# Quantised three-set convolution with residual, normalisations and a recurrent sigmoid layer

A Trainium2 kernel in raw Bass, and a series of changes to it. Each change is traced through the code, then its result is given.

The kernel has two phases, each one block in which every engine runs its own instruction stream and explicit semaphores carry the ordering between engines. Phase 1 walks 64 slabs of [128, 1024]: the sync engine loads `x`, PE transposes tiles and runs the convolution as fp16 high and low part matmuls into four PSUM banks, and the scalar and vector engines normalise, round, clip and sum the three sets into `mem`. The results leave through `t_buf` and `wx_buf` to DRAM scratch, and some semaphores start with a credit so that early waits pass. Phase 2 turns the batch statistics into `scale` and `shift` and runs a recurrence of matmul, vector add and sigmoid, while GpSimd adds `y_w` to `t_w` and the sync engine stores through a ring of four windows. A comparison of start and end states sets `again`, which decides whether further sweeps run.

## The inputs

The reference program's inputs, by name, type and shape:

~~~text
x: float32 [16, 128, 64, 64]
L0_conv_g_pos: float32 [3, 128, 128, 3, 3]
L0_conv_g_neg: float32 [3, 128, 128, 3, 3]
L0_conv_bias: float32 [128]
L0_conv_input_factor: float32 []
L0_conv_output_factor: float32 []
L0_ffn_W: float32 [128, 128]
L0_ffn_V: float32 [128, 128]
L0_ffn_gamma: float32 [128]
L0_ffn_beta: float32 [128]
~~~

## The kernel

This version passes the check below. Parts that the changes do not touch are left out, as marked.

~~~python
import concourse.bass as bass
from concourse import mybir
from contextlib import ExitStack
IMAGES, CH, SIDE = 16, 128, 64
SLABS_PER_IMAGE = 4
SLABS = IMAGES * SLABS_PER_IMAGE
SLAB = 1024
TILE = 512
K = 32
W_SLAB = SLAB // K
KP = K + 2
SETS = 3
COMPS = 4
TAPS = 3
def metaformer(nc, x, g_pos, g_neg, bias, input_factor, output_factor, w_ffn_t, v_t, gamma, beta,
               t_dram, wx_dram, out):
    f32, f16, i32 = mybir.dt.float32, mybir.dt.float16, mybir.dt.int32
    stay = ExitStack()
    with stay:
        bn_sums = stay.enter_context(nc.sbuf_tensor("bn_sums", [CH, 2 * SLABS, 6], f32))
        gamma_col = stay.enter_context(nc.sbuf_tensor("gamma_col", [CH, 1], f32))
        beta_col = stay.enter_context(nc.sbuf_tensor("beta_col", [CH, 1], f32))
        phase1(nc, x, g_pos, g_neg, bias, input_factor, output_factor, w_ffn_t, gamma, beta,
               t_dram, wx_dram, bn_sums, gamma_col, beta_col)
        phase2(nc, v_t, t_dram, wx_dram, out, bn_sums, gamma_col, beta_col)
def phase1(nc, x, g_pos, g_neg, bias, input_factor, output_factor, w_ffn_t, gamma, beta,
           t_dram, wx_dram, bn_sums, gamma_col, beta_col):
    f32, f16, i32 = mybir.dt.float32, mybir.dt.float16, mybir.dt.int32
    ALU, ACT, AX = mybir.AluOpType, mybir.ActivationFunctionType, mybir.AxisListType
    SET_ORDER = [(2, 1.0), (0, 4.0), (1, 2.0)]
    COMP_ORDER = [1, 2, 0, 3]
    LEVELS, VMAX, CUBIC, CUR_SCALE, STEP, QMAX = 127.0, 0.6, 0.1, 0.01, 2.0 ** -8, 16.0
    QCLIP = QMAX / STEP
    FSCALE = 128.0
    GSCALE = 2.0 ** 14
    ROUND = 1.5 * 2.0 ** 23
    EPS_C, EPS_T = 1e-6, 1e-5
    GSLAB = SETS * TAPS * CH
    PAIRS = [(0, 15), (15, 32)]
    MAXQ = 17
    ctx = ExitStack()
    with ctx:
        def sb(name, shape, dt=f32):
            return ctx.enter_context(nc.sbuf_tensor(name, shape, dt))
        def sem(name):
            return ctx.enter_context(nc.semaphore(name))
# ... lines 47 to 52 left out
        H = sb("H", [CH, 2, 2, COMPS, 32, KP], f16)
        L = sb("L", [CH, 2, 2, COMPS, 32, KP], f16)
        Uh = sb("Uh", [CH, COMPS, SETS, TAPS, CH], f16)
        Ul = sb("Ul", [CH, COMPS, SETS, TAPS, CH], f16)
        m1s = sb("m1s", [CH, TILE])
        s_sum = sb("s_sum", [CH, TILE])
        s_dif = sb("s_dif", [CH, TILE])
        Y = sb("Y", [CH, SETS, 16, 2, K])
# ... lines 61 to 78 left out
        fac = sb("fac", [CH, 2])
        so_col = sb("so_col", [CH, 1])
        eps_col = sb("eps_col", [CH, 2])
        round_col = sb("round_col", [CH, SETS])
# ... lines 83 to 87 left out
        banks = [ctx.enter_context(nc.psum_tensor(f"bank{i}", [CH, TILE], f32)) for i in range(8)]
        conv_bank = banks[0:4]
        a_bank, ln_bank, wt_bank, wc_bank = banks[4:8]
        names = """x_loaded0 x_loaded1 x_loaded2 x_loaded3 consts_loaded g_loaded ident_zero ident_set cen_set
            xT_ready lnC_ready tT_ready wT_ready wC_ready conv_done
            m1_copied adc_rounded std_ready x_normed squared hi_ready stdT_ready w_normed wx_copied
            x_stats mv_ready rs_ready nm_ready clip_low clip_high dac_ready wide_ready lo_ready
            m2_used m0_used m3_used clipped summed scaled t_ready
            t_stats mvT_ready rsT_ready bn_ready diff_ready t_stored0 t_stored1 wx_stored0 wx_stored1
            zeroed dve_setup gmax_ready gall_ready wct_done wct_ready""".split()
        s = {n: sem(n) for n in names}
        x_loaded = [s[f"x_loaded{i}"] for i in range(4)]
        t_stored = [s["t_stored0"], s["t_stored1"]]
        wx_stored = [s["wx_stored0"], s["wx_stored1"]]
        CREDIT = {"t_stored0": 16, "t_stored1": 16, "wx_stored0": 16, "wx_stored1": 16, "t_stats": 2,
                  "wT_ready": 4, "wC_ready": 2, "w_normed": 2, "wx_copied": 2, "bn_ready": 4}
        H_f32 = H[:, :, :, :, :, :].rearrange("p a b c d e -> p (a b c d e)").bitcast(f32)
        L_f32 = L[:, :, :, :, :, :].rearrange("p a b c d e -> p (a b c d e)").bitcast(f32)
        g_neg_sb = H_f32[:, 0:TAPS * GSLAB]
        u_tmp = L_f32[:, 0:COMPS * GSLAB]
        graw = L_f32[:, COMPS * GSLAB:(COMPS + TAPS) * GSLAB]
        g_tap = [graw[:, y * GSLAB:(y + 1) * GSLAB] for y in range(TAPS)]
        block = ctx.enter_context(nc.Block())
        class Step:
            def __init__(self, g0, i=None):
                self.g0, self.i = g0, i
                self.conv = g0 >= 0 and (i is not None or g0 < SLABS)
                self.tail = g0 >= 1
                self.prep = i is not None or g0 + 5 < SLABS
                self.transform = g0 + 4 >= 0 and (i is not None or g0 + 4 < SLABS)
            def at(self, per, offset):
                n = per * self.g0 + offset
                return n if self.i is None else n + self.i * (8 * per)
            def wait(self, eng, name, per, offset, of=None):
                credit = CREDIT.get(name, 0)
                if per * self.g0 + offset + credit <= 0 or (self.i is None and per * self.g0 + offset <= 0):
                    return
                eng.wait_ge(s[name], self.at(per, offset + credit))
            def wait_ring(self, eng, name, slab_offset, ring, back):
                n = (self.g0 + slab_offset) // ring + 1 - back
                credit = CREDIT.get(name, 0)
                if self.i is None and n <= 0:
                    return
                count = 16 * n + credit
                eng.wait_ge(s[name], count if self.i is None else count + self.i * (16 * 8 // ring))
        LOOP0, LOOPS = 1, 7
        def run(eng, step):
# ... lines 135 to 141 left out
        def tile_cols(k):
            return slice(k * CH, (k + 1) * CH)
        def slab_of(st, dram, n):
            return dram[n] if st.i is None else dram[bass.ds(n, 1)].rearrange("a c n -> (a c) n")
        @block.sync
        def _(sp):
            sp.dma_start(graw, g_pos.rearrange("c y n -> c (y n)")).then_inc(s["g_loaded"], 16)
            sp.dma_start(g_neg_sb, g_neg.rearrange("c y n -> c (y n)")).then_inc(s["g_loaded"], 16)
            def load_x(slot, slab):
                sp.dma_start(x_buf[:, slot, :], x[slab]).then_inc(x_loaded[slot % 4], 16)
            for slab in range(4):
                load_x(slab, slab)
            sp.dma_start(bias_col[:, :], bias).then_inc(s["consts_loaded"], 16)
            sp.dma_start(gamma_col[:, :], gamma).then_inc(s["consts_loaded"], 16)
            sp.dma_start(beta_col[:, :], beta).then_inc(s["consts_loaded"], 16)
            sp.dma_start(fac[:, 0:1], input_factor).then_inc(s["consts_loaded"], 16)
            sp.dma_start(fac[:, 1:2], output_factor).then_inc(s["consts_loaded"], 16)
            sp.dma_start(w_sb[:, :], w_ffn_t).then_inc(s["consts_loaded"], 16)
            for slab in range(4, 8):
                sp.wait_ge(x_loaded[slab % 4], 16)
                load_x(slab, slab)
            def step(st):
                if not st.tail:
                    return
                prev = (st.g0 - 1) % 8
                slab = st.at(1, -1)
                st.wait(sp, "t_ready", 1, 0)
                sp.dma_start(slab_of(st, t_dram, slab),
                             t_buf[:, prev % 2, :]).then_inc(t_stored[prev % 2], 16)
                if st.g0 + 7 < SLABS or st.i is not None:
                    st.wait_ring(sp, f"x_loaded{prev % 4}", 3, 4, 0)
                    nxt = st.at(1, 7)
                    sp.dma_start(x_buf[:, prev, :], slab_of(st, x, nxt))\
                        .then_inc(x_loaded[prev % 4], 16)
                st.wait(sp, "wx_copied", 2, 0)
                sp.dma_start(slab_of(st, wx_dram, slab),
                             wx_buf[:, prev % 2, :]).then_inc(wx_stored[prev % 2], 16)
            run(sp, step)
            for par in range(2):
                sp.wait_ge(t_stored[par], 16 * (SLABS // 2) + CREDIT["t_stored0"])
                sp.wait_ge(wx_stored[par], 16 * (SLABS // 2) + CREDIT["wx_stored0"])
        @block.gpsimd
        def _(pool):
            for n, credit in CREDIT.items():
                pool.sem_inc(s[n], credit)
            nc.gpsimd.memset(ident[:, :], 0.0).then_inc(s["ident_zero"], 1)
            nc.gpsimd.memset(cen[:, :], -1.0 / CH).then_inc(s["ident_zero"], 1)
            pool.wait_ge(s["ident_zero"], 2)
            nc.gpsimd.affine_select(out=ident[:, :], in_=ident[:, :], compare_op=ALU.not_equal, fill=1.0, base=0,
                                    pattern=[[-1, CH]], channel_multiplier=1).then_inc(s["ident_set"], 1)
            nc.gpsimd.affine_select(out=cen[:, :], in_=cen[:, :], compare_op=ALU.not_equal, fill=1.0 - 1.0 / CH,
                                    base=0, pattern=[[-1, CH]], channel_multiplier=1).then_inc(s["cen_set"], 1)
            nc.gpsimd.memset(wide[:, :, :, :, :], 0.0).then_inc(s["zeroed"], 1)
            pool.wait_ge(s["gmax_ready"], 1)
            nc.gpsimd.partition_all_reduce(gall[:, :], gmax[:, :], CH, bass.bass_isa.ReduceOp.max).then_inc(s["gall_ready"], 1)
            def step(st):
                if not st.transform:
                    return
                part = (st.g0 + 4) % 4
                p, (q0, q1) = part // 2, PAIRS[part % 2]
                n = q1 - q0
                even, odd = wide[:, p, q0:q1, 0, :], wide[:, p, q0:q1, 1, :]
                even2, odd2 = wide[:, p, q0 + 1:q1 + 1, 0, :], wide[:, p, q0 + 1:q1 + 1, 1, :]
                st.wait(pool, "wide_ready", 1, 5)
                for c, (a, b, op) in enumerate([(even, even2, ALU.subtract), (odd, even2, ALU.add),
                                                (even2, odd, ALU.subtract), (odd, odd2, ALU.subtract)]):
                    st.wait(pool, "hi_ready", 4, 4 * 3 + c + 1)
                    st.wait(pool, "lo_ready", 4, 4 * 3 + c + 1)
                    nc.gpsimd.tensor_tensor(diff[:, c, 0:n, :], a, b, op).then_inc(s["diff_ready"], 1)
            run(pool, step)
        @block.scalar
        def _(act):
            act.wait_ge(s["dve_setup"], 1)
            def std(st, t, mean_var, dev, stats_sem, per, off, eps, done):
                st.wait(act, stats_sem, per, off)
                nc.scalar.activation(dev[:, t, :], mean_var[:, t, :, 1], ACT.Sqrt, bias=eps_col[:, eps:eps + 1])\
                    .then_inc(s[done], 1)
            def normalise(st, t):
                st.wait(act, "nm_ready", 2, 10 + t + 1)
                st.wait(act, "lnC_ready", 2, 10 + t - 1)
                for k in range(4):
                    last = nc.scalar.activation(xn[:, t, k, :], a_bank[:, tile_cols(k)], ACT.Identity,
                                                bias=nm_x[:, t, k:k + 1], scale=rs_x[:, t, k:k + 1])
                last.then_inc(s["x_normed"], 1)
            def copy_m1(st, i):
                st.wait(act, "conv_done", 12, 4 * i + 1)
                st.wait(act, "m2_used", 3, i)
                nc.scalar.activation(m1s[:, :], conv_bank[0][:, :], ACT.Copy).then_inc(s["m1_copied"], 1)
            def adc_round(st, i, before):
                st.wait(act, "m3_used", 3, i + 1 - 3 * before)
                yi = Y[:, i, :, :, :].rearrange("p a b c -> p (a b c)")
                nc.scalar.activation(yi, yi, ACT.Identity, bias=round_col[:, i:i + 1],
                                     scale=cs_col[:, i:i + 1]).then_inc(s["adc_rounded"], 1)
            def w_normalise(st, t):
                st.wait(act, "rsT_ready", 2, t - 2 + 1)
                st.wait(act, "wT_ready", 2, t - 2 + 1)
                st.wait(act, "wC_ready", 2, t - 4 + 1)
                for k in range(4):
                    last = nc.scalar.activation(wn[:, t, k, :], wt_bank[:, tile_cols(k)], ACT.Copy,
                                                scale=rs_t[:, t, k:k + 1])
                last.then_inc(s["w_normed"], 1)
            def copy_wx(st, t):
                st.wait(act, "wC_ready", 2, t - 2 + 1)
                par = (st.g0 - 1) % 2
                if t == 0:
                    st.wait_ring(act, f"wx_stored{par}", -1, 2, 1)
                    st.wait(act, "bn_ready", 2, -4)
                nc.scalar.activation(wx_buf[:, par, t * TILE:(t + 1) * TILE], wc_bank[:, :], ACT.Copy)\
                    .then_inc(s["wx_copied"], 1)
            def high_parts(st):
                slab = st.g0 + 4
                part = slab % 4
                p, (q0, q1) = part // 2, PAIRS[part % 2]
                if part == 0:
                    st.wait(act, "conv_done", 12, 0)
                for c in range(COMPS):
                    st.wait(act, "diff_ready", 4, 16 + c + 1)
                    nc.scalar.activation(H[:, (slab // 4) % 2, p, c, q0:q1, :], diff[:, c, 0:q1 - q0, :], ACT.Copy)\
                        .then_inc(s["hi_ready"], 1)
            def step(st):
                if st.tail:
                    adc_round(st, 2, 1)
                if st.prep:
                    std(st, 0, mv_x, sd_x, "mv_ready", 2, 10 + 1, 0, "std_ready")
                if st.conv:
                    copy_m1(st, 0)
                if st.prep:
                    normalise(st, 0)
                if st.transform:
                    high_parts(st)
                if st.conv:
                    adc_round(st, 0, 0)
                if st.conv:
                    copy_m1(st, 1)
                if st.prep:
                    std(st, 1, mv_x, sd_x, "mv_ready", 2, 10 + 2, 0, "std_ready")
                if st.prep:
                    normalise(st, 1)
                if st.tail:
                    std(st, 0, mv_t, sd_t, "mvT_ready", 2, -2 + 1, 1, "stdT_ready")
                if st.conv:
                    adc_round(st, 1, 0)
                if st.tail:
                    w_normalise(st, 0)
                if st.conv:
                    copy_m1(st, 2)
                if st.tail:
                    std(st, 1, mv_t, sd_t, "mvT_ready", 2, -2 + 2, 1, "stdT_ready")
                if st.prep:
                    st.wait(act, "dac_ready", 1, 6)
                    st.wait(act, "wide_ready", 1, 5)
                    nc.scalar.activation(sq[:, :], q[:, :], ACT.Square, scale=CUBIC ** 0.5 * VMAX / (LEVELS * FSCALE))\
                        .then_inc(s["squared"], 1)
                if st.tail:
                    copy_wx(st, 0)
                    w_normalise(st, 1)
                    copy_wx(st, 1)
            run(act, step)
        @block.vector
        def _(dve):
            chain = [0]
            def link(ins):
                chain[0] += 1
                ins.then_inc(s["dve_setup"], 1)
                dve.wait_ge(s["dve_setup"], chain[0])
# ... lines 307 to 340 left out
            def stats(st, t, sums, ready, per, off, done_sums):
                st.wait(dve, ready, per, off)
                for k in range(4):
                    last = nc.vector.bn_stats(sums[:, t, k, :], a_bank[:, tile_cols(k)])
                last.then_inc(s[done_sums], 1)
            def await_sums(st, sums, per, off):
                st.wait(dve, sums, per, off)
            def means(t, sums, mean_var, done):
                for k in range(4):
                    last = nc.vector.bn_aggr(mean_var[:, t, k, :], sums[:, t, k, :])
                last.then_inc(s[done], 1)
            def reciprocal_x(st, t):
                st.wait(dve, "std_ready", 2, 10 + t + 1)
                nc.vector.reciprocal(rs_x[:, t, :], sd_x[:, t, :]).then_inc(s["rs_ready"], 1)
                st.wait(dve, "rs_ready", 2, 10 + t + 1)
                nc.vector.scalar_tensor_tensor(out=nm_x[:, t, :], in0=mv_x[:, t, :, 0], scalar=-1.0, in1=rs_x[:, t, :],
                                               op0=ALU.mult, op1=ALU.mult).then_inc(s["nm_ready"], 1)
            def reciprocal_t(st, t):
                st.wait(dve, "stdT_ready", 2, t - 2 + 1)
                nc.vector.reciprocal(rs_t[:, t, :], sd_t[:, t, :]).then_inc(s["rsT_ready"], 1)
            def clip_low(st, t):
                st.wait(dve, "lnC_ready", 2, 10 + t + 1)
                if t == 0:
                    st.wait(dve, "squared", 1, 5)
                nc.vector.tensor_scalar(q[:, t * TILE:(t + 1) * TILE], ln_bank[:, :], fac[:, 0:1], 1.0,
                                        ALU.mult, ALU.min).then_inc(s["clip_low"], 1)
            def m2_sums(st, i):
                st.wait(dve, "conv_done", 12, 4 * i + 2)
                st.wait(dve, "m1_copied", 3, i + 1)
                nc.vector.tensor_tensor(s_sum[:, :], m1s[:, :], conv_bank[1][:, :], ALU.add)
                nc.vector.tensor_tensor(s_dif[:, :], m1s[:, :], conv_bank[1][:, :], ALU.subtract).then_inc(s["m2_used"], 1)
            def half(bank):
                return bank[:, :].rearrange("p (a b) -> p a b", b=K)
            def even_w(st, i):
                st.wait(dve, "conv_done", 12, 4 * i + 3)
                st.wait(dve, "m2_used", 3, i + 1)
                nc.vector.tensor_tensor(Y[:, i, :, 0, :], half(s_sum), half(conv_bank[2]), ALU.add)\
                    .then_inc(s["m0_used"], 1)
            def odd_w(st, i):
                st.wait(dve, "conv_done", 12, 4 * i + 4)
                nc.vector.tensor_tensor(Y[:, i, :, 1, :], half(s_dif), half(conv_bank[3]), ALU.subtract)\
                    .then_inc(s["m3_used"], 1)
            def flat(i):
                return Y[:, i, :, :, :].rearrange("p a b c -> p (a b c)")
            def adc_clip(st, i, before):
                w = SET_ORDER[i][1]
                st.wait(dve, "adc_rounded", 3, i + 1 - 3 * before)
                nc.vector.tensor_scalar(flat(i), flat(i), (ROUND - QCLIP) * w, (ROUND + QCLIP) * w, ALU.max, ALU.min)\
                    .then_inc(s["clipped"], 1)
            def adc_sum(st, i, before, out_):
                st.wait(dve, "clipped", 3, i + 1 - 3 * before)
                if i == 2:
                    st.wait(dve, "summed", 2, 1 - 2 * before)
                nc.vector.scalar_tensor_tensor(out=out_, in0=flat(i), scalar=ROUND * SET_ORDER[i][1], in1=flat(0),
                                               op0=ALU.subtract, op1=ALU.add).then_inc(s["summed"], 1)
            def scale_out(st):
                st.wait(dve, "summed", 2, 0)
                nc.vector.tensor_scalar(mem[:, :], mem[:, :], ROUND, so_col[:, 0:1], ALU.subtract, ALU.mult)\
                    .then_inc(s["scaled"], 1)
            def residual(st):
                prev = (st.g0 - 1) % 8
                st.wait(dve, "scaled", 1, 0)
                st.wait_ring(dve, f"t_stored{prev % 2}", -1, 2, 1)
                st.wait(dve, "wT_ready", 2, -4)
                nc.vector.scalar_tensor_tensor(out=t_buf[:, prev % 2, :], in0=mem[:, :], scalar=bias_col[:, 0:1],
                                               in1=x_buf[:, prev, :], op0=ALU.add, op1=ALU.add).then_inc(s["t_ready"], 1)
            def low_parts(st):
                slab = st.g0 + 4
                part = slab % 4
                p, (q0, q1) = part // 2, PAIRS[part % 2]
                if part == 0:
                    st.wait(dve, "conv_done", 12, 0)
                for c in range(COMPS):
                    place = (slice(None), (slab // 4) % 2, p, c, slice(q0, q1), slice(None))
                    st.wait(dve, "hi_ready", 4, 16 + c + 1)
                    nc.vector.tensor_tensor(L[place], diff[:, c, 0:q1 - q0, :], H[place], ALU.subtract)\
                        .then_inc(s["lo_ready"], 1)
            def bn_tile(st, t):
                st.wait(dve, "wx_copied", 2, t - 2 + 1)
                n = st.at(2, t - 2)
                out_ = bn_sums[:, n, :] if st.i is None else bn_sums[:, bass.ds(n, 1), :]
                nc.vector.bn_stats(out_, wx_buf[:, (st.g0 - 1) % 2, t * TILE:(t + 1) * TILE])\
                    .then_inc(s["bn_ready"], 1)
            def step(st):
                if st.prep:
                    stats(st, 0, st_x, "xT_ready", 2, 10 + 1, "x_stats")
                    await_sums(st, "x_stats", 2, 10 + 1)
                if st.tail:
                    adc_clip(st, 2, 1)
                if st.prep:
                    means(0, st_x, mv_x, "mv_ready")
                    reciprocal_x(st, 0)
                if st.tail:
                    adc_sum(st, 2, 1, mem[:, :])
                if st.conv:
                    m2_sums(st, 0)
                if st.tail:
                    scale_out(st)
# ... lines 439 to 444 left out
                if st.transform:
                    low_parts(st)
                if st.prep:
                    clip_low(st, 0)
                    stats(st, 1, st_x, "xT_ready", 2, 10 + 2, "x_stats")
# ... lines 450 to 496 left out
                if st.prep:
# ... lines 498 to 502 left out
                    nc.vector.scalar_tensor_tensor(out=rows, in0=sq[:, :].rearrange("p (a k) -> p a k", k=K), scalar=1.0,
                                                   in1=q[:, :].rearrange("p (a k) -> p a k", k=K),
                                                   op0=ALU.add, op1=ALU.mult).then_inc(s["wide_ready"], 1)
                if st.tail:
                    bn_tile(st, 1)
            run(dve, step)
        @block.tensor
        def _(pe):
            pe.wait_ge(s["ident_set"], 1)
            pe.wait_ge(s["cen_set"], 1)
            pe.wait_ge(s["consts_loaded"], 16 * 6)
            nc.tensor.matmul(wt_bank[:, 0:CH], cen[:, :], w_sb[:, :], start=True, stop=True).then_inc(s["wct_done"], 1)
            pe.wait_ge(s["wct_ready"], 1)
            def transpose_x(st, t):
                slab = st.g0 + 5
                if t == 0:
                    st.wait_ring(pe, f"x_loaded{slab % 4}", 5, 4, 0)
                    st.wait(pe, "t_stats", 2, -2)
                st.wait(pe, "x_normed", 2, 10 + t)
                for k in range(4):
                    last = nc.tensor.transpose(a_bank[:, tile_cols(k)], x_buf[:, slab % 8, t * TILE + k * CH:t * TILE + (k + 1) * CH],
                                               ident[:, :])
                last.then_inc(s["xT_ready"], 1)
            def transpose_back(st, t):
                st.wait(pe, "x_normed", 2, 10 + t + 1)
                st.wait(pe, "clip_low", 2, 10 + t)
                for k in range(4):
                    last = nc.tensor.transpose(ln_bank[:, tile_cols(k)], xn[:, t, k, :], ident[:, :])
                last.then_inc(s["lnC_ready"], 1)
            def t_cols(st, t, k):
                return t_buf[:, (st.g0 - 1) % 2, t * TILE + k * CH:t * TILE + (k + 1) * CH]
            def transpose_t(st, t):
                if t == 0:
                    st.wait(pe, "t_ready", 1, 0)
                    if st.prep:
                        st.wait(pe, "x_normed", 2, 12)
                st.wait(pe, "t_stats", 2, t - 2)
                for k in range(4):
                    last = nc.tensor.transpose(a_bank[:, tile_cols(k)], t_cols(st, t, k), ident[:, :])
                last.then_inc(s["tT_ready"], 1)
            def times_w(st, t):
                if t == 0:
                    st.wait(pe, "t_ready", 1, 0)
                st.wait(pe, "w_normed", 2, t - 2)
                for k in range(4):
                    last = nc.tensor.matmul(wt_bank[:, tile_cols(k)], t_cols(st, t, k), wct[:, :], start=True, stop=True)
                last.then_inc(s["wT_ready"], 1)
            def transpose_w(st, t):
                st.wait(pe, "w_normed", 2, t - 2 + 1)
                st.wait(pe, "wx_copied", 2, t - 2)
                for k in range(4):
                    last = nc.tensor.transpose(wc_bank[:, tile_cols(k)], wn[:, t, k, :], ident[:, :])
                last.then_inc(s["wC_ready"], 1)
            TAP_ROW = [[(1, 0), (0, 1), (1, 1)], [(0, 1), (1, 1), (0, 2)]]
            def conv(st, j):
                i, c = j // 4, COMP_ORDER[j % 4]
                slab = st.g0 % 8
                img, p, half_w = slab // 4, slab % 4 // 2, slab % 2
                if j == 0 and slab % 4 == 0:
                    st.wait(pe, "hi_ready", 4, 16)
                    st.wait(pe, "lo_ready", 4, 16)
                st.wait(pe, ["m1_copied", "m2_used", "m0_used", "m3_used"][j % 4], 3, i)
                out_ = conv_bank[j % 4][:, :].rearrange("p (a b) -> p a b", b=K)
                g = SET_ORDER[i][0]
                n = 0
                for tap in range(TAPS):
                    row_p, k0 = TAP_ROW[p][tap]
                    place = (slice(None), img, row_p, c, slice(16 * half_w, 16 * half_w + 16), slice(k0, k0 + K))
                    for weights, moving in ((Uh, H), (Ul, H), (Uh, L)):
                        last = nc.tensor.matmul(out_, weights[:, c, g, tap, :], moving[place], start=(n == 0),
                                                stop=(n == 3 * TAPS - 1))
                        n += 1
                last.then_inc(s["conv_done"], 1)
            BETWEEN = {0: [(transpose_x, 0, "prep")], 2: [(transpose_back, 0, "prep")], 3: [(transpose_x, 1, "prep")],
                       6: [(times_w, 0, "tail")], 7: [(transpose_back, 1, "prep"), (transpose_t, 0, "tail")],
                       9: [(transpose_w, 0, "tail"), (times_w, 1, "tail"), (transpose_t, 1, "tail")],
                       11: [(transpose_w, 1, "tail")]}
            def step(st):
                for j in range(12):
                    for what, t, kind in BETWEEN.get(j, []):
                        if (st.prep if kind == "prep" else st.tail):
                            what(st, t)
                    if st.conv:
                        conv(st, j)
            run(pe, step)
def phase2(nc, v_t, t_dram, wx_dram, out, bn_sums, gamma_col, beta_col):
    f32, i32 = mybir.dt.float32, mybir.dt.int32
    ALU, ACT, AX = mybir.AluOpType, mybir.ActivationFunctionType, mybir.AxisListType
    EPS_BN = 1e-5
    TOLERANCE = 2.0 ** -18
    STEPS = SIDE * SIDE // K
    WIN = 8
    RING = 4
    ROUNDS = STEPS // (WIN * RING)
    WARM = 2
    GROUPS = 2
    GI = IMAGES // GROUPS
    COLS = WIN * K
# ... lines 601 to 603 left out
    with ctx:
        def sb(name, shape, dt=f32):
            return ctx.enter_context(nc.sbuf_tensor(name, shape, dt))
        def sem(name):
            return ctx.enter_context(nc.semaphore(name))
# ... lines 609 to 623 left out
        zp = [[ctx.enter_context(nc.psum_tensor(f"zp{g}{n}", [CH, 512], f32)) for n in range(2)] for g in range(GROUPS)]
# ... lines 625 to 635 left out
        ADDED_CREDIT = 2
        block = ctx.enter_context(nc.Block())
        def steps_before(v, r, u):
            return (v * ROUNDS + r) * (RING * WIN) + (WARM + u) * WIN
        def windows_before(v, r, u):
            return (v * ROUNDS + r) * RING + u
        def prev_y(slot, jj, g):
            imgs = slice(g * GI, (g + 1) * GI)
            return y_w[:, slot, imgs, jj - 1, :] if jj else y_w[:, 1 - slot, imgs, WIN - 1, :]
        def cols(bank):
            return bank[:, 0:GI * K].rearrange("p (b k) -> p b k", k=K)
        def rounds(eng, v, do_round):
            with eng.Fori(0, ROUNDS) as r:
                do_round(v, r)
        def if_again(eng, sweep, after=None):
            eng.wait_ge(again_ready, 1)
            with eng.If(eng.value_load(again[0:1, 0:1], min_val=0, max_val=1) > 0):
                with eng.Fori(1, K) as v:
                    sweep(v)
                if after is not None:
                    after()
        @block.sync
        def _(sp):
            sp.dma_start(vt[:, :], v_t).then_inc(v_loaded, 16)
            def window(view, s, u):
                return view[s, u] if isinstance(s, int) else view[bass.ds(s, 1), u].rearrange("a c b n -> (a c) b n")
            def load_wx(s, u, slot):
                sp.dma_start(wx_w[:, slot, :, :, :].rearrange("c b j k -> c b (j k)"), window(wx_win, s, u))\
                    .then_inc(wx_in[slot], 16)
            def load(s, u):
                load_wx(s, u, u)
                sp.dma_start(t_w[:, u, :, :, :].rearrange("c b j k -> c b (j k)"), window(t_win, s, u))\
                    .then_inc(t_in[u], 16)
            def store(v, r, u):
                sp.wait_ge(added, windows_before(v, r, u) + 1 + ADDED_CREDIT)
                w = r * RING + u
                dst = out[w] if isinstance(r, int) else out[bass.ds(w, 1)].rearrange("a c n -> (a c) n")
                sp.dma_start(dst, t_w[:, u, :, :, :].rearrange("c b j k -> c (b j k)")).then_inc(stored[u], 16)
            def sweep(v):
                with sp.Fori(0, ROUNDS - 1) as r:
                    for u in range(RING):
                        store(v, r, u)
                        if u:
                            sp.wait_ge(stored[u - 1], (v * ROUNDS + r + 1) * 16)
                            load(r + 1, u - 1)
                    sp.wait_ge(stored[RING - 1], (v * ROUNDS + r + 1) * 16)
                    load(r + 1, RING - 1)
                for u in range(RING):
                    store(v, ROUNDS - 1, u)
            for n in range(WARM):
                load_wx(RING - 1, RING - WARM + n, RING - WARM + n)
            for u in range(RING):
                if u >= RING - WARM:
                    for g in range(GROUPS):
                        sp.wait_ge(z_ready[g], (u - (RING - WARM) + 1) * WIN)
                load(0, u)
            sweep(0)
            for u in range(RING):
                sp.wait_ge(stored[u], ROUNDS * 16)
            def again_sweep(v):
                for u in range(RING):
                    sp.wait_ge(stored[u], v * (ROUNDS * 16))
                for u in range(RING):
                    load(0, u)
                sweep(v)
            def again_sweeps():
                for u in range(RING):
                    sp.wait_ge(stored[u], K * ROUNDS * 16)
            if_again(sp, again_sweep, again_sweeps)
        @block.gpsimd
        def _(pool):
            pool.sem_inc(added, ADDED_CREDIT)
            def do_round(v, r):
                for u in range(RING):
                    pool.wait_ge(t_in[u], (v * ROUNDS + r + 1) * 16)
                    for g in range(GROUPS):
                        pool.wait_ge(y_ready[g], steps_before(v, r, u) + WIN)
                    tt = t_w[:, u, :, :, :].rearrange("c b j k -> c (b j k)")
                    yy = y_w[:, u % 2, :, :, :].rearrange("c b j k -> c (b j k)")
                    nc.gpsimd.tensor_tensor(tt, tt, yy, ALU.add).then_inc(added, 1)
            rounds(pool, 0, do_round)
            pool.wait_ge(worst_ready, 1)
            nc.gpsimd.partition_all_reduce(worst_all[:, :], worst[:, :], CH, bass.bass_isa.ReduceOp.max)\
                .then_inc(worst_all_ready, 1)
            if_again(pool, lambda v: rounds(pool, v, do_round))
        @block.scalar
        def _(act):
            act.wait_ge(params, 1)
            nc.scalar.activation(dev[:, :], mean_var[:, 1:2], ACT.Sqrt, bias=eps[:, 0:1]).then_inc(dev_ready, 1)
            act.wait_ge(affine_ready, 1)
            def window(slot, n0):
                for jj in range(WIN):
                    for g in range(GROUPS):
                        act.wait_ge(z_ready[g], n0 + jj + 1)
                        nc.scalar.activation(y_w[:, slot, g * GI:(g + 1) * GI, jj, :], z[:, g, jj % 2, :, :],
                                             ACT.Sigmoid, bias=shift[:, 0:1]).then_inc(y_ready[g], 1)
            for n in range(WARM):
                window(n, n * WIN)
            def do_round(v, r):
                for u in range(RING):
                    act.wait_ge(added, windows_before(v, r, u) - 1 + ADDED_CREDIT)
                    window(u % 2, steps_before(v, r, u))
            rounds(act, 0, do_round)
            if_again(act, lambda v: rounds(act, v, do_round))
        @block.vector
        def _(dve):
            nc.vector.memset(eps[:, :], EPS_BN)
            nc.vector.memset(y_w[:, 1, :, WIN - 1, :], 0.0).then_inc(start_ready, 1)
            nc.vector.bn_aggr(mean_var[:, :], bn_sums[:, :, :].rearrange("p n s -> p (n s)")).then_inc(params, 1)
            dve.wait_ge(dev_ready, 1)
            nc.vector.reciprocal(dev[:, :], dev[:, :]).then_inc(link, 1)
            dve.wait_ge(link, 1)
            nc.vector.tensor_tensor(scale[:, :], gamma_col[:, :], dev[:, :], ALU.mult).then_inc(link, 1)
            dve.wait_ge(link, 2)
            nc.vector.tensor_tensor(shift[:, :], mean_var[:, 0:1], scale[:, :], ALU.mult).then_inc(link, 1)
            dve.wait_ge(link, 3)
            nc.vector.tensor_tensor(shift[:, :], beta_col[:, :], shift[:, :], ALU.subtract).then_inc(affine_ready, 1)
            def window(slot, n0):
                for jj in range(WIN):
                    for g in range(GROUPS):
                        dve.wait_ge(vy_ready[g], n0 + jj + 1)
                        if not (isinstance(n0, int) and n0 + jj < 2):
                            dve.wait_ge(y_ready[g], n0 + jj - 1)
                        nc.vector.scalar_tensor_tensor(out=z[:, g, jj % 2, :, :],
                                                       in0=wx_w[:, slot, g * GI:(g + 1) * GI, jj, :],
                                                       scalar=scale[:, 0:1], in1=cols(zp[g][jj % 2]),
                                                       op0=ALU.mult, op1=ALU.add).then_inc(z_ready[g], 1)
            for n in range(WARM):
                dve.wait_ge(wx_in[RING - WARM + n], 16)
                window(RING - WARM + n, n * WIN)
            last_y = y_w[:, 1, :, WIN - 1, :]
            def set_start(v, steps):
                for g in range(GROUPS):
                    dve.wait_ge(y_ready[g], steps)
                dve.wait_ge(added, windows_before(v, 0, 0) + ADDED_CREDIT)
                nc.vector.tensor_copy(ends[:, :, :], last_y).then_inc(ends_copied, 1)
                dve.wait_ge(ends_copied, v + 1)
                nc.vector.tensor_copy(last_y[:, :, 1:K], ends[:, :, 0:K - 1])
                nc.vector.memset(last_y[:, :, 0:1], 0.0).then_inc(start_ready, 1)
            def do_round(v, r):
                for u in range(RING):
                    warm = 16 if u >= RING - WARM else 0
                    dve.wait_ge(wx_in[u], (v * ROUNDS + r + 1) * 16 + warm)
                    window(u, steps_before(v, r, u))
            set_start(0, WARM * WIN)
            rounds(dve, 0, do_round)
            for g in range(GROUPS):
                dve.wait_ge(y_ready[g], WARM * WIN + STEPS)
            nc.vector.tensor_tensor(drift[:, :, :], last_y, ends[:, :, :], ALU.subtract).then_inc(drift_ready, 1)
            dve.wait_ge(drift_ready, 1)
            nc.vector.tensor_reduce(worst[:, :], drift[:, :, :].rearrange("c b k -> c (b k)"), AX.X, ALU.max,
                                    apply_absolute_value=True).then_inc(worst_ready, 1)
            dve.wait_ge(worst_all_ready, 1)
            nc.vector.tensor_scalar(again[:, :], worst_all[:, :], TOLERANCE, 0.0, ALU.is_le, ALU.is_equal)\
                .then_inc(again_ready, 1)
            def again_sweep(v):
                set_start(v, steps_before(v, 0, 0))
                rounds(dve, v, do_round)
            if_again(dve, again_sweep)
        @block.tensor
        def _(pe):
            pe.wait_ge(v_loaded, 16)
            pe.wait_ge(start_ready, 1)
            def window(slot, n0):
                for jj in range(WIN):
                    for g in range(GROUPS):
                        if not (isinstance(n0, int) and n0 + jj < 1):
                            pe.wait_ge(y_ready[g], n0 + jj)
                        if not (isinstance(n0, int) and n0 + jj < 2):
                            pe.wait_ge(z_ready[g], n0 + jj - 1)
                        nc.tensor.matmul(cols(zp[g][jj % 2]), vt[:, :], prev_y(slot, jj, g), start=True, stop=True)\
                            .then_inc(vy_ready[g], 1)
            for n in range(WARM):
                window(n, n * WIN)
            def do_round(v, r):
                pe.wait_ge(start_ready, v + 2)
                for u in range(RING):
                    window(u % 2, steps_before(v, r, u))
            rounds(pe, 0, do_round)
            if_again(pe, lambda v: rounds(pe, v, do_round))
def kernel(x, L0_conv_g_pos, L0_conv_g_neg, L0_conv_bias, L0_conv_input_factor, L0_conv_output_factor,
# ... lines 817 to 821 left out
    def slabs(a):
        a = np.asarray(a).reshape(IMAGES, CH, K, 2, 2, W_SLAB)
        return a.transpose(0, 3, 4, 1, 5, 2).reshape(SLABS, CH, SLAB)
    def taps(g):
        return np.asarray(g).transpose(2, 3, 0, 4, 1).reshape(CH, TAPS, SETS * TAPS * CH)
    def column(a):
        return np.broadcast_to(np.asarray(a).reshape(-1, 1), (CH, 1))
# ... lines 829 to 836 left out
    ins = {n[3:]: nc.dram_tensor(n, a.shape, f32, kind="ExternalInput").ap() for n, a in arrays.items()}
    t_dram = nc.dram_tensor("t_scratch", [SLABS, CH, SLAB], f32).ap()
    wx_dram = nc.dram_tensor("wx_scratch", [SLABS, CH, SLAB], f32).ap()
    n_win = 16
    out = nc.dram_tensor("out", [n_win, CH, IMAGES * SIDE * SIDE // n_win], f32, kind="ExternalOutput").ap()
# ... lines 842 to 846 left out
~~~

## The check

Each version is built for the chip and then run in the instruction-level simulator with its race detector on. The run must end, and the outputs must be finite and agree with the reference within bounds. A version can fail by a data race (a PSUM bank conflict among them), a semaphore race, a deadlock, NaN or inf, wrong values, a read of memory that it has not written, or a refusal by the build. The simulator fills memory that was never written with NaN and refuses most reads of bytes that still belong to an earlier tile.

## Change 1, to the kernel above

~~~diff
--- before.py
+++ after.py
@@ -27,7 +27,7 @@
            t_dram, wx_dram, bn_sums, gamma_col, beta_col):
     f32, f16, i32 = mybir.dt.float32, mybir.dt.float16, mybir.dt.int32
     ALU, ACT, AX = mybir.AluOpType, mybir.ActivationFunctionType, mybir.AxisListType
-    SET_ORDER = [(2, 1.0), (0, 4.0), (1, 2.0)]
+    SET_ORDER = [(2, 2.0), (0, 4.0), (1, 2.0)]
     COMP_ORDER = [1, 2, 0, 3]
     LEVELS, VMAX, CUBIC, CUR_SCALE, STEP, QMAX = 127.0, 0.6, 0.1, 0.01, 2.0 ** -8, 16.0
     QCLIP = QMAX / STEP
~~~

The change raises the weight of the first `SET_ORDER` entry, set 2, from 1.0 to 2.0 and leaves every other line as it was. Two things are to be checked: whether the constant `ROUND` subtracted in `scale_out` equals the offset that `adc_sum` leaves in `mem`, and whether the three sets enter `mem` with the relative weights that the reference gives them.

`adc_clip` bounds slot `i` by `(ROUND - QCLIP) * w` and `(ROUND + QCLIP) * w`, where `w` is `SET_ORDER[i][1]` and `QCLIP` is 16 / 2^-8 = 4096. With the new entry, slot 0 lies within 8192 of 2 × 12582912. Each `adc_sum` subtracts `ROUND * SET_ORDER[i][1]`, the offset of slot `i` alone, and adds `flat(0)` as it stands. Slot 0's own offset is therefore never removed there, and `mem` holds 2 × `ROUND` plus the signal. `scale_out` subtracts a single `ROUND`, so 12582912 is left in every element before the multiplication by `so_col`.

As to relative weights, the clips let the slots contribute at most 2, 4 and 2 times 4096, together 32768. Whatever ratio the reference asks for, that range is 384 times smaller than the leftover and cannot cancel it.

The scaled leftover passes through `residual` into `t_buf` and `t_dram`. Phase 2 adds only sigmoid outputs to that stream, so `out` is finite but far from the reference.

Verdict: it gives wrong values.

Result: the version gave wrong values.

~~~text
output 0 (16, 128, 64, 64): relative error 1.605e+03 (under 2e-2 is asked for); farthest at (8, 111, 34, 59): 2458.87060546875 for 1.268997311592102
~~~

## Change 2, to the kernel above

~~~diff
--- before.py
+++ after.py
@@ -682,6 +682,11 @@
                     load(r + 1, RING - 1)
                 for u in range(RING):
                     store(v, ROUNDS - 1, u)
+                count = (v + 1) * (ROUNDS * 16)
+                count = count if isinstance(count, int) else sp.snap(count)
+                sp.wait_ge(v_loaded, 16)
+                for u in range(RING):
+                    sp.wait_ge(stored[u], count)
             for n in range(WARM):
                 load_wx(RING - 1, RING - WARM + n, RING - WARM + n)
             for u in range(RING):
@@ -690,18 +695,11 @@
                         sp.wait_ge(z_ready[g], (u - (RING - WARM) + 1) * WIN)
                 load(0, u)
             sweep(0)
-            for u in range(RING):
-                sp.wait_ge(stored[u], ROUNDS * 16)
             def again_sweep(v):
-                for u in range(RING):
-                    sp.wait_ge(stored[u], v * (ROUNDS * 16))
                 for u in range(RING):
                     load(0, u)
                 sweep(v)
-            def again_sweeps():
-                for u in range(RING):
-                    sp.wait_ge(stored[u], K * ROUNDS * 16)
-            if_again(sp, again_sweep, again_sweeps)
+            if_again(sp, again_sweep)
         @block.gpsimd
         def _(pool):
             pool.sem_inc(added, ADDED_CREDIT)
~~~

The change moves the waits on `stored` to the end of `sweep`, with a snapped count in repeat sweeps and an added wait on `v_loaded`, and drops `again_sweeps`. Two things are to be checked: whether `count` equals the total that each `stored[u]` reaches by the end of sweep `v`, and whether every last store has finished before a later `load(0, u)` rewrites `t_w`.

`STEPS` is 4096 // 32 = 128, and `ROUNDS` is 128 // (8 * 4) = 4. A sweep calls `store` for each `u` in three trips of `sp.Fori(0, ROUNDS - 1)` and once more for `ROUNDS - 1`, so each `stored[u]` gains 4 × 16 = 64. `count` is `(v + 1) * 64`, which is exactly the total at the end of sweep `v`: 64 after sweep 0 and 2048 after sweep 31. In repeat sweeps `v` is a loop variable, and `sp.snap(count)` takes its value for that trip. `v_loaded` reaches 16 through the first DMA that the sync engine issues in phase 2, so this wait needs no other engine.

Within a sweep, every store on `stored[u]` is awaited before the next one on that semaphore is issued. The full count therefore means that the store has landed, as the Trainium skill's DMA page states for completion increments. The sync engine passes all four waits before it reaches a later `load(0, u)`, so each `t_w` slot has been read. The awaited stores need nothing issued after them. On either path through `if_again`, the last sweep's stores are awaited before the end.

Verdict: it passes the check.

Result: the version passed the check.

## Change 3, on top of change 2

~~~diff
--- before.py
+++ after.py
@@ -682,11 +682,6 @@
                     load(r + 1, RING - 1)
                 for u in range(RING):
                     store(v, ROUNDS - 1, u)
-                count = (v + 1) * (ROUNDS * 16)
-                count = count if isinstance(count, int) else sp.snap(count)
-                sp.wait_ge(v_loaded, 16)
-                for u in range(RING):
-                    sp.wait_ge(stored[u], count)
             for n in range(WARM):
                 load_wx(RING - 1, RING - WARM + n, RING - WARM + n)
             for u in range(RING):
~~~

The change deletes the closing waits on `v_loaded` and `stored` from `sweep`, so the sync engine continues directly after issuing the last four stores. Two things are to be checked: whether each last store has finished reading its `t_w` slot before `load(0, u)` in a repeat sweep writes it, and whether all stores to `out` are known complete when the kernel ends.

`sweep` now ends with `store(v, ROUNDS - 1, u)` for four slots and no wait. In a repeat sweep `load(0, u)` follows and writes the `t_w` slot that this store reads. The last waits inside the loop, at `r` = 2, ask for `(v * ROUNDS + r + 1) * 16`, which covers only the first three stores of the sweep. The Trainium skill's DMA page gives the completion semaphore as the ordering an author has. This pair of store and load arises only in the branch that `again` selects.

After sweep 0 each `stored[u]` rises to 4 × 16 = 64, while the highest wait on it was 48. Only the sync engine waits on `stored`. Its next wait is `again_ready`, which the vector engine raises from `drift` without regard to the last four stores.

When the branch is skipped, the program ends with no engine ordered after the four increments from 48 to 64. A taken branch leaves sweep 31's last stores open in the same way. The final windows of `out` are not known to have landed, and this is a semaphore race at the program's end.

Verdict: it fails with a semaphore race.

Result: the version failed with a semaphore race.

~~~text
SemaphoreRace: The program ends on core 0 but no engine of the core is ordered after these semaphore increments. Wait for each on core 0 before the program ends (a plain Pool drain also waits for Pool's own DMAs):
  semaphore $163 stored0: SP (I-7465) (incremented it to 64)
  semaphore $164 stored1: SP (I-7467) (incremented it to 64)
  semaphore $165 stored2: SP (I-7469) (incremented it to 64)
  semaphore $166 stored3: SP (I-7471) (incremented it to 64)
~~~
